# A change to a kernel

A Trainium2 kernel in raw Bass. Each change is traced through the code before it is run; then its result is given, and at the end why.

## The inputs

The reference program's inputs, by name, type and shape:

~~~text
x: float32 [6250, 256]
src: int32 [106250]
dst: int32 [106250]
L0_gnn_W_layer: float32 [256, 256]
L0_gnn_b_layer: float32 [256]
L0_gnn_w_a1: float32 [1, 256]
L0_gnn_b_a1: float32 [1]
L0_gnn_w_a2: float32 [1, 256]
L0_gnn_b_a2: float32 [1]
L0_mix_W_qkv: float32 [256, 768]
L0_mix_b_qkv: float32 [768]
L0_mix_W_out: float32 [256, 256]
L0_mix_b_out: float32 [256]
L0_ffn_router_w: float32 [8, 256]
L0_ffn_w1: float32 [8, 682, 256]
L0_ffn_w2: float32 [8, 256, 682]
L0_ffn_w3: float32 [8, 682, 256]
~~~

## The kernel

This version passes the check below. Parts that the changes do not touch are left out, as marked.

~~~python
from contextlib import ExitStack
import concourse.bass as bass
from concourse import mybir
ALU = mybir.AluOpType
ACT = mybir.ActivationFunctionType
AX = mybir.AxisListType
F32 = mybir.dt.float32
I32 = mybir.dt.int32
BF16 = mybir.dt.bfloat16
P = 128
N = 6250
C = 256
E = 106250
NT = 50
LAST = N - 48 * P
NB = 7
SW = NB * P
HEAD = 6 * P * P
ROWS6 = (E - HEAD) // P
REST6 = E - HEAD - ROWS6 * P
PAD0 = 64
NBK = 49
# ... lines 23 to 31 stand in the diff
FH = F // 2
FC = 6
FL = F - 5 * P
NE = 8
LATE = 2
MT = 106
SLOPE = 0.01
EPS = 1e-5
def build(nc, x, src, dst, w_h, w_hT, b_h, w_a, b_a, w_qkv, w_vT, b_qkv, w_out, b_out, b_cols, w_router, w13, w2, out):
    assert (E + NBK * 127) // P <= GT <= SW and ROWS6 < PAD0 and (2 * N + NE * 127) // P <= MT
    ctx = ExitStack()
    with ctx:
        def sem(name):
            return ctx.enter_context(nc.semaphore(name))
        psum_all = ctx.enter_context(nc.psum_tensor("psum", [P, 8 * 512], F32))
        def dram(name, shape, dt):
            return nc.dram_tensor(name, shape, dt).ap()
        table_d = dram("table", [DUMMY + 1, TW], F32)
# ... lines 50 to 52 left out
        xs_d = dram("expert_in", [MT * P, TW], F32)
        ACC_W, W2_W, W13_W = NT * TW, NE * FC * C, NE * 2 * 2 * F
        R1, R2, R3, R4 = 0, ACC_W, ACC_W + W2_W, ACC_W + W2_W + W13_W
        arena = ctx.enter_context(nc.sbuf_tensor("arena", [P, 52900], F32))
        at = {1: R1, 2: R2, 3: R3, 4: R4}
        ends = {1: R3, 2: R3, 3: R4, 4: 52900}
        def take(region, width, dt=F32, parts=P):
            a = at[region]
            at[region] += width
            assert at[region] <= ends[region], (region, dict(at))
            v = arena[0:parts, a:a + width]
            return v if dt == F32 else v.bitcast(dt)
# ... lines 65 to 67 left out
        ident, ones, before, iota = take(4, P), take(4, P), take(4, P), take(4, P)
# ... lines 69 to 71 left out
        shift = take(4, 1)
# ... lines 73 to 80 left out
        ohb, prod = arena[:, R1:R1 + GT], arena[:, R1 + GT:R1 + 2 * GT]
# ... lines 82 to 87 left out
        keys = take(1, SW, I32)
# ... lines 89 to 102 left out
        first = take(1, 2 * NT)
        edge = take(1, 2)
        bweight = take(1, 1)
# ... lines 106 to 112 left out
        psum = [psum_all[:, i * 512:(i + 1) * 512] for i in range(8)]
# ... lines 114 to 134 left out
        def S(name):
            name = carry.get(name, (name, 0))[0]
            if name not in s:
                s[name] = sem(name)
            return s[name]
        def after(name, value):
            return value + carry[name][1]
        def due(value):
            return not isinstance(value, int) or value > 0
        class Order:
            def __init__(self, eng, name):
                self.eng, self.name, self.n = eng, name, 0
# ... lines 147 to 150 left out
        def phase(eng, k):
            eng.drain().then_inc(S("stage_done"), 1)
            eng.wait_ge(S("stage_done"), 5 * k)
        QK, H0, VO0, A0 = 0, 2 * C, 3 * C, 4 * C
        wc = wcat.rearrange("p (k n) -> p k n", k=2)
        x_in = [take(2, C) for _ in range(2)]
        xn = [take(2, C) for _ in range(2)]
        xnt = [take(2, C) for _ in range(2)]
        qk = take(2, 2 * C)
        q2, q4, k2, kn, kn2 = (take(2, C) for _ in range(5))
        gt_sb = take(2, 2 * C)
        g1_row, bvo_row = take(2, C, parts=1), take(2, C, parts=1)
        hb = [take(2, TW) for _ in range(2)]
        base = [take(2, C) for _ in range(2)]
        q2t = [take(2, C) for _ in range(2)]
        b_col = take(2, 4)
        bo_row = take(2, C)
        mean_w = take(2, 8)
        lane_i = take(2, NT, I32)
        q2s, q4s, fac2 = (take(2, NT) for _ in range(3))
        fac = take(4, NT)
        st6, mv, rstd = take(2, 12), take(2, 2), take(2, 2)
        k2s, rk, rkv = take(2, 1), take(2, 1), take(2, 1)
        kscale = take(2, 2)
# ... lines 175 to 204 stand in the diff
        mix_q, mix_b = [m[:, 0:C] for m in mix_in], [m[:, C:2 * C] for m in mix_in]
        xn2 = [take(2, C) for _ in range(4)]
        xn2t = [take(2, C) for _ in range(2)]
        st2 = take(2, 6)
        mv2 = [take(2, 2) for _ in range(2)]
        std2 = [take(2, 2) for _ in range(2)]
        rden = take(2, NT)
        logits = take(4, NT * NE)
        restart(1)
# ... lines 214 to 221 left out
        etile_i = take(1, NE, I32)
# ... lines 223 to 228 left out
        xd = [[take(1, TW) for _ in range(2)] for _ in range(4)]
        restart(1)
        xs = [take(1, TW) for _ in range(2)]
        slot_gate = [take(1, 1) for _ in range(2)]
        unused = take(1, 1)
        slot_row = [take(1, 1, I32) for _ in range(2)]
# ... lines 235 to 241 left out
        def ds(i, n=1):
            return slice(i, i + n) if isinstance(i, int) else bass.ds(i, n)
# ... lines 244 to 250 left out
        def sort_sync(sp):
            sp.wait_ge(S("edges_cleared"), 1)
            for to, of in ((row_t, src), (col_t, dst)):
                sp.dma_start(to[:, 0:HEAD // P], of[0:HEAD].rearrange("(p t) -> p t", p=P)).then_inc(S("edges_in"), 16)
                sp.dma_start(to[0:ROWS6, HEAD // P:SW], of[HEAD:HEAD + ROWS6 * P].rearrange("(p t) -> p t", p=ROWS6))\
                    .then_inc(S("edges_in"), 16)
                sp.dma_start(to[ROWS6:ROWS6 + 1, HEAD // P:HEAD // P + REST6],
                             of[HEAD + ROWS6 * P:E].rearrange("(o t) -> o t", o=1)).then_inc(S("edges_in"), 16)
            for e in range(NE - LATE):
                sp.dma_start(w13_sb[:, e * 4 * F:(e + 1) * 4 * F], w13[:, e * 4 * F:(e + 1) * 4 * F]).then_inc(S("w13_in"), 16)
        def project_sync(sp):
            def ld(dst_, src_):
                sp.dma_start(dst_, src_).then_inc(S("weights_in"), 16)
            rows = "(k p) n -> p k n"
# ... lines 265 to 275 left out
            def step(i, b):
                if not (isinstance(i, int) and i >= NT):
                    if due(i - 1):
                        sp.wait_ge(S("base_ready"), i - 1)
                    sp.dma_start(x_in[b][:, :], x.rearrange("(t p) c -> t p c", p=P)[i] if isinstance(i, int)
                                 else x.rearrange("(t p) c -> t p c", p=P)[bass.ds(i, 1), :, :].rearrange("a p c -> (a p) c"))\
                        .then_inc(S(f"x_in{b}"), 16)
                if not (isinstance(i, int) and i < 2):
                    j = i - 2
                    def tile_of(t):
                        return t[j] if isinstance(j, int) else t[bass.ds(j, 1), :, :].rearrange("a p c -> (a p) c")
                    if due(j + 1):
                        sp.wait_ge(S("table_ready"), j + 1)
                    sp.dma_start(tile_of(table_d[0:NT * P, :].rearrange("(t p) c -> t p c", p=P)), hb[b][:, :]).then_inc(S(f"row_out{b}"), 16)
                    if due(j + 1):
                        sp.wait_ge(S("base_ready"), j + 1)
                    sp.dma_start(tile_of(base_d), base[b][:, :]).then_inc(S(f"row_out{b}"), 16)
                    if due(j + 1):
                        sp.wait_ge(S("q2t_ready"), j + 1)
                    sp.sem_inc(S("sync_steps"), 1)
                    sp.dma_start(tile_of(q2t_d), q2t[b][:, :]).then_inc(S(f"row_out{b}"), 16)
# ... lines 297 to 304 left out
            sp.dma_start(table_d[DUMMY:DUMMY + 1, :], zeros[0:1, 0:TW]).then_inc(S("cleared"), 16)
            sp.dma_start(out[NT * P:, :], zeros[:, 0:C]).then_inc(S("cleared"), 16)
            sp.dma_start(xs_d.rearrange("(p a r) c -> p a (r c)", p=P, r=2),
                         zeros.unsqueeze(1).to_broadcast([P, MT // 2, 2 * TW])).then_inc(S("cleared"), 16)
# ... lines 309 to 311 left out
        def project_tensor(pe):
            mm = nc.tensor.matmul
# ... lines 314 to 325 left out
            for j in range(2):
                last = mm(psum[4][:, 0:2], b_col[:, 2 + j:3 + j].to_broadcast([P, P]), wa_sb[:, 2 * j:2 * j + 2],
                          start=(j == 0), stop=(j == 1))
            last.then_inc(S("folded"), 1)
# ... lines 330 to 333 left out
            def step(i, b):
                if not (isinstance(i, int) and i >= NT):
# ... lines 336 to 339 left out
                    nc.tensor.transpose(psum[3][:, P:C], xn[b][:, P:C], ident[:, :]).then_inc(S("xnt_done"), 1)
# ... lines 341 to 350 left out
                    for c in range(2):
                        last = mm(psum[7][:, 0:2], xnt[b][:, c * P:(c + 1) * P], wc[:, c, A0:A0 + 2], start=(c == 0), stop=(c == 1))
                    last.then_inc(S("hv_done"), 1)
                if not (isinstance(i, int) and i < 1):
# ... lines 355 to 360 left out
                    nc.tensor.transpose(psum[4][:, P:C], q2[:, P:C], ident[:, :]).then_inc(S("q2t_done"), 1)
# ... lines 362 to 369 left out
                    for c in range(2):
                        last = mm(psum[6][:, C + c:C + c + 1], kn2[:, c * P:(c + 1) * P], ones[:, 0:1], start=False, stop=False,
                                  skip_group_check=True)
                    last.then_inc(S("sums_done"), 1)
# ... lines 374 to 379 left out
        def sort_scalar(act):
# ... lines 381 to 387 left out
            for k in range(8, 18):
                D = 1 << (k - 8)
                R = turn_r[0]
# ... lines 391 to 400 left out
                if D < P:
                    last = nc.scalar.activation(halves(R[:, 512:SW], D, 1), halves(rows_ps[:, 512:SW], D, 1), ACT.Copy)
                elif D == P:
                    last = nc.scalar.activation(R[:, 640:SW], rows_ps[:, 640:SW], ACT.Copy)
                elif D == 2 * P:
                    last = nc.scalar.activation(R[:, 640:SW], rows_ps[:, 640:SW], ACT.Copy)
                else:
                    last = nc.scalar.activation(R[:, 512:SW], rows_ps[:, 512:SW], ACT.Copy)
                last.then_inc(S("rows_lifted"), 1)
# ... lines 410 to 415 left out
        def project_scalar(act):
            a = nc.scalar.activation
            def step(i, b):
                if not (isinstance(i, int) and i >= NT):
# ... lines 420 to 422 left out
                    a(xnt[b][:, :], psum[3][:, 0:C], ACT.Copy).then_inc(S("xnt_ready"), 1)
                if not (isinstance(i, int) and i < 1):
# ... lines 425 to 444 left out
                    a(q2t[1 - b][:, :], psum[4][:, 0:C], ACT.Copy).then_inc(S("q2t_ready"), 1)
# ... lines 446 to 456 left out
        def project_vector(dve):
# ... lines 458 to 478 left out
            for m in range(2):
                last = v.tensor_scalar(bias[:, m * C:(m + 1) * C], bias[:, m * C:(m + 1) * C], mean_w[:, 4 + m:5 + m], None,
                                       ALU.subtract)
            for b in range(2):
                last = v.memset(hb[b][:, C:C + 1], 1.0)
            last.then_inc(S("wcat_ready"), 1)
# ... lines 485 to 546 left out
        def mix_tensor(pe):
            mm = nc.tensor.matmul
            pe.wait_ge(S("gt_copied"), 1)
            for ck in range(2):
                for cx in range(2):
                    mm(psum[1][:, ck * C:(ck + 1) * C], gt_sb[:, cx * C + ck * P:cx * C + ck * P + P], wc[:, cx, VO0:VO0 + C],
                       start=(cx == 0), stop=False)
                last = mm(psum[1][:, ck * C:(ck + 1) * C], g1_row[:, ck * P:(ck + 1) * P], bvo_row[:, :], start=False, stop=True)
            last.then_inc(S("kw_done"), 1)
        def mix_vector(dve):
# ... lines 557 to 572 left out
            o(v.tensor_scalar(fac2[:, :], fac2[:, :], 1e-12, None, ALU.max))
            dve.wait_ge(S("v_mix"), o.n)
            o(v.reciprocal(fac2[:, :], fac2[:, :]))
            dve.wait_ge(S("v_mix"), o.n)
            o(v.tensor_tensor(fac[:, :], fac[:, :], fac2[:, :], ALU.mult))
            dve.wait_ge(S("kw_done"), 1)
            for ck in range(2):
                last = v.tensor_scalar(kw_sb[:, ck * C:(ck + 1) * C], psum[1][:, ck * C:(ck + 1) * C], kscale[:, ck:ck + 1],
                                       float(N) ** -0.5, ALU.mult, ALU.mult)
# ... lines 582 to 588 stand in the diff
            nc.tensor.transpose(psum[0][0:NT, 2 * P:3 * P], a12.rearrange("p (t c) -> p t c", c=2)[:, :, 0], ident[:, :])\
                .then_inc(S("turned"), 1)
            pe.wait_ge(S("a2_least"), 1)
# ... lines 592 to 605 stand in the diff
                .then_inc(S("a2_least"), 1)
            dve.wait_ge(S("turned"), 1)
            v.tensor_copy(edge[0:NT, 0:1], psum[0][0:NT, 0:1])
            v.tensor_copy(edge[0:NT, 1:2], psum[0][0:NT, P:P + 1])
            o(v.tensor_copy(a1_rows[0:NT, :], psum[0][0:NT, 2 * P:3 * P]))
            dve.wait_ge(S("v_tables"), o.n)
            o(v.tensor_scalar(prod[0:NT, :], tile_f[0:NT, :], edge[0:NT, 1:2], None, ALU.is_lt))
            dve.wait_ge(S("v_tables"), o.n)
            o(v.scalar_tensor_tensor(ohb[0:NT, :], tile_f[0:NT, :], edge[0:NT, 0:1], prod[0:NT, :], ALU.is_ge, ALU.mult))
            dve.wait_ge(S("least_turned"), 1)
            o(v.tensor_reduce(small[0:1, 1:2], psum[7][0:1, 0:P], AX.X, ALU.min))
            dve.wait_ge(S("v_tables"), o.n)
            v.memset(prod[0:NT, 0:1], 0.0)
            v.tensor_tensor(prod[0:NT, 1:GT], ohb[0:NT, 1:GT], ohb[0:NT, 0:GT - 1], ALU.mult)
# ... lines 620 to 816 stand in the diff
            with eng.Fori(1, n // 2) as k:
                step(k * 2, 0)
                step(k * 2 + 1, 1)
            for i in range(n, n + lag):
                step(i, i % 2)
        def quads(eng, step, lag):
            for i in range(NT + lag):
                step(i, i % 4, i // 4)
        def route_sync(sp):
            sp.dma_start(router.rearrange("p (k n) -> p k n", k=2), w_router.rearrange("(k p) n -> p k n", p=P))\
                .then_inc(S("router_in"), 16)
            def step(i, j, k):
                if live(i, 0, NT):
                    if due(i - 3):
                        sp.wait_ge(S("x2_ready"), after("x2_ready", i - 3))
                    sp.dma_start(mix_in[j][:, :], tile_of(mix_d, i)).then_inc(S(f"mix_in{j}"), 16)
                if live(i, 3, NT):
                    sp.wait_ge(S("x2_ready"), after("x2_ready", i - 2))
                    sp.dma_start(tile_of(out[0:NT * P, :].rearrange("(t p) c -> t p c", p=P), i - 3), acc[:, ds((i - 3) * TW, C)]).then_inc(S("x2_out"), 16)
                if live(i, 5, NT):
                    place = (j - 5) % 4
                    sp.wait_ge(S("xn2_ready"), after("xn2_ready", i - 4))
                    sp.dma_start(tile_of(xn2_d, i - 5), xn2[place][:, :]).then_inc(S(f"xn2_out{place}"), 16)
# ... lines 840 to 843 left out
        def route_tensor(pe):
            mm = nc.tensor.matmul
            pe.wait_ge(S("router_in"), 16)
            def step(i, j, k):
                b = j % 2
                if live(i, 0, NT):
# ... lines 850 to 852 left out
                    for c in range(2):
                        last = mm(psum[b][:, 0:C], mix_q[j][:, c * P:(c + 1) * P], kw_sb[:, c * C:(c + 1) * C],
                                  start=(c == 0), stop=(c == 1))
                    last.then_inc(S("mix_done"), 1)
                if live(i, 5, NT):
# ... lines 858 to 861 left out
                    for c in range(2):
                        last = mm(psum[4 + bl][:, 0:NE], xn2t[bl][:, c * P:(c + 1) * P], router[:, c * NE:(c + 1) * NE],
                                  start=(c == 0), stop=(c == 1))
                    last.then_inc(S("logits_done"), 1)
                if live(i, 4, NT):
# ... lines 867 to 871 left out
                    nc.tensor.transpose(psum[2 + bt][:, P:C], xn2[(j - 4) % 4][:, P:C], ident[:, :]).then_inc(S("xn2_turned"), 1)
# ... lines 873 to 875 left out
            mm(psum[6][:, NE:2 * NE], before[:, :], tot[:, :], start=True, stop=True).then_inc(S("totals_done"), 1)
        def route_scalar(act):
            def step(i, j, k):
                b = j % 2
                if live(i, 2, NT):
                    t = i - 2
                    act.wait_ge(S("var2_ready"), t + 1)
                    nc.scalar.activation(std2[b][:, 1:2], std2[b][:, 0:1], ACT.Sqrt).then_inc(S("std2_ready"), 1)
                if live(i, 4, NT):
                    bt, t = (j - 4) % 2, i - 4
                    act.wait_ge(S("xn2_turned"), t + 1)
                    if due(t - 1):
                        act.wait_ge(S("logits_done"), after("logits_done", t - 1))
                    nc.scalar.activation(xn2t[bt][:, :], psum[2 + bt][:, 0:C], ACT.Copy).then_inc(S("xn2t_ready"), 1)
# ... lines 890 to 892 left out
            nc.scalar.activation(pz[:, 0:NT], pz[:, 0:NT], ACT.Exp).then_inc(S("exps_ready"), 1)
        def route_vector(dve):
# ... lines 895 to 901 left out
            def step(i, j, k):
                b = j % 2
                if live(i, 2, NT):
# ... lines 905 to 909 left out
                    v.bn_stats(st2[:, :], acc[:, ds(t * TW, C)]).then_inc(S("st_done"), 1)
# ... lines 911 to 921 left out
                if live(i, 1, NT):
                    t1 = i - 1
                    here = acc[:, ds(t1 * TW, C)]
# ... lines 925 to 934 left out
                if live(i, 6, NT):
                    bl, tl = (j - 6) % 2, i - 6
                    dve.wait_ge(S("logits_done"), after("logits_done", tl + 1))
                    v.tensor_copy(logits[:, ds(tl * NE, NE)], psum[4 + bl][:, 0:NE]).then_inc(S("logits_ready"), 1)
                if live(i, 3, NT):
# ... lines 940 to 943 left out
                    turn = t3 // 4 if isinstance(i, int) else (k if j == 3 else k - 1)
                    if not isinstance(i, int) or turn > 0:
                        dve.wait_ge(S(f"xn2_out{place}"), after(f"xn2_out{place}", turn * 16))
                    v.tensor_scalar(xn2[(j - 3) % 4][:, :], acc[:, ds(t3 * TW, C)], mv2[bt][:, 0:1], std2[bt][:, 0:1],
                                    ALU.subtract, ALU.mult).then_inc(S("xn2_ready"), 1)
# ... lines 949 to 952 left out
            def step(ins):
                o(ins)
                dve.wait_ge(S("v_route"), o.n)
# ... lines 956 to 975 left out
            v.tensor_tensor(pz[:, 0:NT], top[:, NT:2 * NT], top[:, 0:NT], ALU.subtract).then_inc(S("exponents_ready"), 1)
# ... lines 977 to 987 left out
            for e in range(NE):
                last = v.tensor_tensor_scan(incl.rearrange("p (t e) -> p t e", e=NE)[:, :, e], ones[:, 0:2 * NT],
# ... lines 990 to 1028 left out
        def dispatch_sync(sp):
            piece = NE * FC * C // (NFULL // 4)
            def step(i, j):
                if not (isinstance(i, int) and i < 4):
                    if due((i - j) * 8):
                        sp.wait_ge(S(f"sent{j}"), (i - j) * 8)
                for k in range(2):
                    sp.dma_start(xd[j][k][:, 0:C], tile_of(xn2_d, i)).then_inc(S(f"xd_in{j}"), 16)
                if j == 1 and not (isinstance(i, int) and i < 4):
                    late = LATE * 4 * F // (NFULL // 4 - 1)
                    part = ds((i - 5) * (late // 4) + (NE - LATE) * 4 * F, late)
                    sp.dma_start(w13_sb[:, part], w13[:, part]).then_inc(S("w13_in"), 16)
                if j == 3:
                    part = ds((i - 3) * (piece // 4), piece)
                    sp.dma_start(w2_sb[:, part], w2[:, part]).then_inc(S("w2_in"), 16)
# ... lines 1044 to 1046 left out
            def step(i, j):
                if not (isinstance(i, int) and i < 4):
                    if due((i - j) * 8):
                        dve.wait_ge(S(f"sent{j}"), (i - j) * 8)
                nc.vector.tensor_copy(xd[j][0][:, C:TW], fv[:, 0, ds(i), :].rearrange("p a c -> p (a c)"))
                nc.vector.tensor_copy(xd[j][1][:, C:TW], fv[:, 1, ds(i), :].rearrange("p a c -> p (a c)"))\
                    .then_inc(S("fields_ready"), 1)
            fours(dve, step, 0)
        def dispatch_pool(pool):
            def step(i, j):
                pool.wait_ge(S(f"xd_in{j}"), (i - j) * 8 + 32)
                pool.wait_ge(S("fields_ready"), i + 1)
                n = lanes(i)
                for k in range(2):
                    pool.indirect_dma_start(xs_d[:, :], bass.IndirectOffsetOnAxis(ap=pos_i[0:n, k * NT + i:k * NT + i + 1], axis=0),
                                            xd[j][k][0:n, :], None).then_inc(S(f"sent{j}"), 16)
# ... lines 1063 to 1066 left out
            def step(i, b):
                if live(i, 0, MT):
                    if due(i - 1):
                        sp.wait_ge(S("fields_taken"), i - 1)
                    sp.dma_start(xs[b][:, :], tile_of(xs_d.rearrange("(t p) c -> t p c", p=P), i)).then_inc(S(f"xs_in{b}"), 16)
            pairs(sp, step, 0, MT)
        def experts_tensor(pe):
            mm = nc.tensor.matmul
            pe.wait_ge(S("w13_in"), 16 * (NE - LATE + NFULL // 4 - 1))
            pe.wait_ge(S("w2_in"), 16 * (NFULL // 4))
            def turn(i, b):
                pe.wait_ge(S(f"xs_in{b}"), after(f"xs_in{b}", (i - b) * 8 + 16))
                if due(i):
                    pe.wait_ge(S("xst_ready"), after("xst_ready", i))
                nc.tensor.transpose(psum[0][:, 0:P], xs[b][:, 0:P], ident[:, :])
                nc.tensor.transpose(psum[0][:, P:C], xs[b][:, P:C], ident[:, :]).then_inc(S("xs_turned"), 1)
            def hidden(i, b, h, e):
                if due(i):
                    pe.wait_ge(S(f"gg{h}_ready"), after(f"gg{h}_ready", i))
                for m in range(2):
                    for c in range(2):
                        last = mm(psum[1 + 2 * h + m][:, 0:FH], xst[b][:, c * P:(c + 1) * P],
                                  w13_sb[:, bass.ds(e * (4 * F) + (c * 2 * F + m * F + h * FH), FH)],
                                  start=(c == 0), stop=(c == 1))
                last.then_inc(S(f"hidden{h}_done"), 1)
            def step(i, b):
# ... lines 1093 to 1098 left out
                if live(i, 1, MT):
# ... lines 1100 to 1106 left out
                    nc.tensor.transpose(psum[6][0:FL, P:2 * P], gg[1 - b][:, 5 * P:F], ident[:, :]).then_inc(S("gg_turned"), 1)
# ... lines 1108 to 1111 left out
                if live(i, 1, MT):
# ... lines 1113 to 1117 left out
                    for c in range(FC):
                        n = P if c < FC - 1 else FL
                        last = mm(psum[7][:, 0:C], ggt[1 - b][0:n, c * P:(c + 1) * P],
# ... lines 1121 to 1200 left out
            def step(i, b):
                pool.wait_ge(S("fields_taken"), i + 1)
                pool.wait_ge(S("yo_ready"), after("yo_ready", i + 1))
                if due(i):
                    pool.wait_ge(S(f"added{1 - b}"), after(f"added{1 - b}", (i + b) * 8))
                pool.sem_inc(S("pool_steps"), 1)
                pool.indirect_dma_start(out[:, :], bass.IndirectOffsetOnAxis(ap=slot_row[b][:, 0:1], axis=0), yo[b][:, :], None,
                                        compute_op=ALU.add).then_inc(S(f"added{b}"), 16)
# ... lines 1209 to 1228 left out
        def sort_vector(dve):
# ... lines 1230 to 1241 left out
            for j in range(7):
                last = v.tensor_scalar(bits_i[:, j:j + 1], lane_ci[:, :], j, 1, ALU.logical_shift_right, ALU.bitwise_and)
# ... lines 1244 to 1323 left out
            for k in range(8, 18):
                D = 1 << (k - 8)
# ... lines 1326 to 1506 left out
~~~

## The check

Each version is built for the chip and then run in the instruction-level simulator with its race detector on. The run must end, and the outputs must be finite and agree with the reference within bounds. A version can fail by a data race, a semaphore race, a deadlock, NaN or inf, wrong values, a read of memory that it has not written, or a refusal by the build. The simulator fills memory that was never written with NaN and refuses most reads of bytes that still belong to an earlier tile.

## Change 1, to the kernel above

~~~diff
--- before.py
+++ after.py
@@ -23,9 +23,9 @@
 LAST_KEY = 63 * 256 + 127
 KEY_BASE = 1 << 14
 GT = 880
-G = 4
+G, H = 8, 4
 NG = GT // G
-RING = 8
+RING = 10
 TW = C + 2
 DUMMY = NT * P
 F = 682
@@ -175,30 +175,32 @@
         kw_sb = take(4, 2 * C)
         a1_rows = take(2, P)
         a1t_at = at[4]
-        a1t, same = take(4, GT), take(4, GT)
-        bt_i = take(4, GT, I32)
-        tile_f, tile_i = same, bt_i
+        level = take(4, 2 * GT + 1)
+        a1t, m_all = level[:, 0:GT], level[:, GT:2 * GT + 1]
+        same = take(4, GT)
+        bt_i = take(4, GT // 2, I32)
+        tile_f, tile_i = same, level[:, GT:2 * GT].bitcast(I32)
+        bt_f = take(2, GT, I32, parts=1)
         restart(2)
         acc = arena[:, R1:R1 + ACC_W]
         col_all = take(2, GT, I32)
-        lane_all = take(2, GT, I32)
+        rows = take(2, RING * H * TW)
+        rows_in = [rows[:, j * H * TW:(j + 1) * H * TW] for j in range(RING)]
         lane_row = take(2, GT // 2, BF16)
         iota_b = take(2, P // 2, BF16)
+        nb_c = [take(2, G + 1) for _ in range(2)]
+        a2s = [take(2, G) for _ in range(2)]
+        tile_max, lin, rise = take(2, G), take(2, G), take(2, G)
+        score, leaky, zarg = take(2, G), take(2, G), take(2, G)
+        rel = take(2, G)
+        wexp = [take(2, G) for _ in range(2)]
+        alpha = [take(2, G) for _ in range(3)]
         at[5], ends[5] = R3 + (NE - LATE) * 4 * F, R4
-        rows_in = [take(2, G * TW) for _ in range(RING - 2)] + [take(5, G * TW) for _ in range(2)]
-        hot = [take(5, G * P // 2, BF16) for _ in range(RING)]
-        masked = [take(2, G * P) for _ in range(2)]
-        member = [take(2, G * P) for _ in range(2)]
-        weight = [take(2, G * P), take(5, G * P)]
-        a2s = [take(2, G) for _ in range(2)]
-        tile_max = take(2, G)
-        nb = [take(2, G) for _ in range(2)]
-        lin = take(2, G)
-        lb = [take(2, 2 * G + 1) for _ in range(2)]
-        dm0, dm = take(2, G), take(2, G)
-        alpha = [take(2, G) for _ in range(RING)]
-        score, leaky, zarg = take(2, G), take(2, G), take(2, G)
-        wexp = [take(2, G) for _ in range(2)]
+        hot = [take(5, G * P // 2, BF16) for _ in range(3)]
+        masked = [take(5, H * P) for _ in range(2)]
+        member = [take(5, H * P) for _ in range(2)]
+        weight = [take(5, H * P) for _ in range(2)]
+        lane_all = masked[0][:, 0:GT // 2].bitcast(I32), masked[1][:, 0:GT // 2].bitcast(I32)
         at[4] = a1t_at
         restart(2)
         mix_in = [take(2, 2 * C) for _ in range(4)]
@@ -582,7 +584,7 @@
             last.then_inc(S("kw_ready"), 1)
         def tables_tensor(pe):
             mm = nc.tensor.matmul
-            H = GT // 2
+            HW = GT // 2
             pe.wait_ge(S("kw_ready"), 1)
             nc.tensor.transpose(psum[0][0:NT, 0:P], first[:, 0:NT], ident[:, :])
             nc.tensor.transpose(psum[0][0:NT, P:2 * P], first[:, NT:2 * NT], ident[:, :])
@@ -592,14 +594,14 @@
             nc.tensor.transpose(psum[7][0:1, 0:P], small[:, 0:1], ident[:, :]).then_inc(S("least_turned"), 1)
             pe.wait_ge(S("tables_ready"), 1)
             for h in range(2):
-                mm(psum[1 + h][:, 0:H], ones[0:NT, :], prod[0:NT, h * H:(h + 1) * H], start=True, stop=True)
-                mm(psum[3 + h][:, 0:H], a1_rows[0:NT, :], ohb[0:NT, h * H:(h + 1) * H], start=True, stop=True)
-                mm(psum[5 + h][0:1, 0:H], bweight[0:NT, :], ohb[0:NT, h * H:(h + 1) * H], start=True, stop=True)
+                mm(psum[1 + h][:, 0:HW], ones[0:NT, :], prod[0:NT, h * HW:(h + 1) * HW], start=True, stop=True)
+                mm(psum[3 + h][:, 0:HW], a1_rows[0:NT, :], ohb[0:NT, h * HW:(h + 1) * HW], start=True, stop=True)
+                mm(psum[5 + h][0:1, 0:HW], bweight[0:NT, :], ohb[0:NT, h * HW:(h + 1) * HW], start=True, stop=True)
             mm(psum[0][:, 0:1], ones[0:1, :], small[0:1, 2:3], start=True, stop=True).then_inc(S("tables_done"), 1)
         def tables_vector(dve):
             v = nc.vector
             o = Order(dve, "v_tables")
-            H = GT // 2
+            HW = GT // 2
             o(v.tensor_copy(tile_f[:, :], tile_i[:, :]))
             o(v.tensor_scalar(bweight[:, :], lane_i[:, 0:1], -1.0, float(NT - 1), ALU.mult, ALU.add))
             v.tensor_reduce(small[:, 0:1], a12.rearrange("p (t c) -> p t c", c=2)[:, :, 1], AX.X, ALU.min)\
@@ -620,197 +622,254 @@
             v.tensor_scalar(small[0:1, 2:3], small[0:1, 1:2], -1.0, 1.0, ALU.mult, ALU.add).then_inc(S("tables_ready"), 1)
             dve.wait_ge(S("tables_done"), 1)
             for h in range(2):
-                v.tensor_copy(same[:, h * H:(h + 1) * H], psum[1 + h][:, 0:H])
-                v.tensor_copy(a1t[:, h * H:(h + 1) * H], psum[3 + h][:, 0:H])
-                v.tensor_scalar(bt_i[0:1, h * H:(h + 1) * H], psum[5 + h][0:1, 0:H], -float(TW), float((NT - 1) * TW),
-                                ALU.mult, ALU.add)
-            v.tensor_copy(shift[:, :], psum[0][:, 0:1])
-        def steady(eng, step, lag):
-            for i in range(NG + lag):
-                step(i, i % RING, i // RING)
+                v.tensor_copy(same[:, h * HW:(h + 1) * HW], psum[1 + h][:, 0:HW])
+                v.tensor_copy(a1t[:, h * HW:(h + 1) * HW], psum[3 + h][:, 0:HW])
+                o(v.tensor_scalar(bt_f[0:1, h * HW:(h + 1) * HW], psum[5 + h][0:1, 0:HW], -float(TW), float((NT - 1) * TW),
+                                  ALU.mult, ALU.add))
+            o(v.tensor_copy(shift[:, :], psum[0][:, 0:1]))
+            dve.wait_ge(S("v_tables"), o.n)
+            pairs_of = bt_f.rearrange("o (t k) -> o t k", k=2)
+            o(v.tensor_scalar(bt_i[0:1, :], pairs_of[:, :, 1], 14, None, ALU.logical_shift_left))
+            o(v.memset(m_all[:, 0:1], 0.0))
+            dve.wait_ge(S("v_tables"), o.n)
+            o(v.tensor_tensor(bt_i[0:1, :], bt_i[0:1, :], pairs_of[:, :, 0], ALU.bitwise_or))
+            dve.wait_ge(S("v_tables"), o.n)
         def live(i, lag, n=NG):
             return not isinstance(i, int) or 0 <= i - lag < n
         def gather_pool(pool):
             pool.wait_ge(S("cols_ready"), 1)
-            def step(i, j, k):
-                if live(i, 0):
-                    if due((i - RING + 1) * G):
-                        pool.wait_ge(S("product_done"), (i - RING + 1) * G)
-                    for q in range(G):
-                        t = i * G + q
-                        pool.indirect_dma_start(rows_in[j][:, q * TW:(q + 1) * TW], None, table_d[:, :],
-                                                bass.IndirectOffsetOnAxis(ap=col_all[:, t:t + 1], axis=0))\
-                            .then_inc(S(f"rows_in{j}"), 16)
-            steady(pool, step, 0)
+            for u in range(2 * NG):
+                j = u % RING
+                if u >= RING:
+                    pool.wait_ge(S("product_done"), (u - RING + 1) * H)
+                for q in range(H):
+                    t = u * H + q
+                    pool.indirect_dma_start(rows_in[j][:, q * TW:(q + 1) * TW], None, table_d[:, :],
+                                            bass.IndirectOffsetOnAxis(ap=col_all[:, t:t + 1], axis=0))\
+                        .then_inc(S(f"rows_in{j}"), 16)
         def gather_tensor(pe):
             mm = nc.tensor.matmul
-            def step(i, j, k):
-                if live(i, 2):
-                    b, t = j % 2, i - 2
-                    pe.wait_ge(S("shift_ready"), t + 1)
-                    pe.wait_ge(S("member_ready"), t + 1)
-                    if due(t - 1):
-                        pe.wait_ge(S("z_ready"), t - 1)
-                    for q in range(G):
-                        last = mm(psum[2 + b][:, 2 * q:2 * q + 2], member[b][:, q * P:(q + 1) * P], lb[b][:, q:q + G + 2:G + 1],
-                                  start=True, stop=True)
-                    last.then_inc(S("edge_done"), 1)
-                if live(i, 4):
-                    b, g, t = j % 2, (j - 4) % RING, i - 4
-                    for q in range(G):
-                        pe.wait_ge(S("weight_ready"), t * G + q + 1)
-                        if due((t - 1) * G + q + 1):
-                            pe.wait_ge(S("acc_done"), (t - 1) * G + q + 1)
-                        mm(psum[4 + q][:, 0:C + 1], weight[b][:, q * P:(q + 1) * P], rows_in[g][:, q * TW:q * TW + C + 1],
-                           start=True, stop=True).then_inc(S("product_done"), 1)
-                if live(i, 0):
-                    b = j % 2
-                    if due(i - 1):
-                        pe.wait_ge(S("member_ready"), i - 1)
-                    for q in range(G):
-                        pe.wait_ge(S("masked_ready"), i * G + q + 1)
-                        last = nc.tensor.transpose(psum[b][:, q * P:(q + 1) * P], masked[b][:, q * P:(q + 1) * P], ident[:, :])
-                    last.then_inc(S("masked_turned"), 1)
-            steady(pe, step, 4)
+            def turn(g, h):
+                if g >= 1:
+                    pe.wait_ge(S("member_ready"), 2 * (g - 1) + h + 1)
+                    pe.wait_ge(S("max_done"), 2 * (g - 1) + h + 1)
+                for q in range(H):
+                    pe.wait_ge(S("masked_ready"), g * G + h * H + q + 1)
+                    last = nc.tensor.transpose(psum[h][:, q * P:(q + 1) * P], masked[h][:, q * P:(q + 1) * P], ident[:, :])
+                last.then_inc(S("masked_turned"), 1)
+            def product(g, h):
+                for q in range(H):
+                    t = g * G + h * H + q
+                    pe.wait_ge(S("weight_ready"), t + 1)
+                    if t >= H:
+                        pe.wait_ge(S("acc_done"), t - H + 1)
+                    mm(psum[4 + q][:, 0:C + 1], weight[h][:, q * P:(q + 1) * P],
+                       rows_in[(2 * g + h) % RING][:, q * TW:q * TW + C + 1], start=True, stop=True)\
+                        .then_inc(S("product_done"), 1)
+            def levels(g):
+                pe.wait_ge(S("shift_ready"), g + 1)
+                if g >= 2:
+                    pe.wait_ge(S("z_ready"), g - 1)
+                for q in range(G):
+                    t = g * G + q
+                    if q % H == 0:
+                        pe.wait_ge(S("member_ready"), 2 * g + q // H + 1)
+                    last = mm(psum[2 + g % 2][:, 2 * q:2 * q + 2], member[q // H][:, q % H * P:(q % H + 1) * P],
+                              level[:, t:t + GT + 2:GT + 1], start=True, stop=True)
+                last.then_inc(S("edge_done"), 1)
+            for i in range(NG + 1):
+                if i < NG:
+                    turn(i, 0)
+                if i >= 1:
+                    product(i - 1, 0)
+                if i < NG:
+                    turn(i, 1)
+                if i >= 1:
+                    product(i - 1, 1)
+                if i < NG:
+                    levels(i)
         def gather_scalar(act):
             a = nc.scalar.activation
-            def step(i, j, k):
-                if live(i, 0):
-                    act.wait_ge(S("hot_ready"), i + 1)
-                    if due(i - 1):
-                        act.wait_ge(S("masked_turned"), i - 1)
-                    for q in range(G):
-                        a(masked[j % 2][:, q * P:(q + 1) * P], hot[j][:, q * P:(q + 1) * P], ACT.Copy,
-                          scale=a2s[j % 2][:, q:q + 1]).then_inc(S("masked_ready"), 1)
-                if live(i, 3):
-                    b, t = (j - 3) % 2, i - 3
-                    act.wait_ge(S("z_ready"), t + 1)
-                    if due((t - 1) * G):
-                        act.wait_ge(S("weight_ready"), (t - 1) * G)
-                    a(wexp[b][:, :], zarg[:, :], ACT.Exp).then_inc(S("wexp_ready"), 1)
-                    act.wait_ge(S("wexp_ready"), t + 1)
-                    if due((t - 1) * G):
-                        act.wait_ge(S("product_done"), (t - 1) * G)
-                    for q in range(G):
-                        a(weight[b][:, q * P:(q + 1) * P], hot[(j - 3) % RING][:, q * P:(q + 1) * P], ACT.Copy,
-                          scale=wexp[b][:, q:q + 1]).then_inc(S("weight_ready"), 1)
-                if live(i, 1):
-                    b = (j - 1) % 2
-                    act.wait_ge(S("max_done"), i)
-                    if due(i - 2):
-                        act.wait_ge(S("edge_done"), i - 2)
-                    a(member[b][:, :], psum[b][:, :], ACT.Sign).then_inc(S("member_ready"), 1)
-                    act.wait_ge(S("dm_ready"), i)
-                    if due((i - RING) * G):
-                        act.wait_ge(S("acc_done"), (i - RING) * G)
-                    a(alpha[(j - 1) % RING][:, :], dm[:, :], ACT.Exp).then_inc(S("alpha_ready"), 1)
-            steady(act, step, 3)
+            def mask(g, h):
+                if h == 0:
+                    act.wait_ge(S("hot_ready"), g + 1)
+                    act.wait_ge(S("a2s_ready"), g + 1)
+                if g >= 1:
+                    act.wait_ge(S("masked_turned"), 2 * (g - 1) + h + 1)
+                for q in range(H):
+                    r = h * H + q
+                    a(masked[h][:, q * P:(q + 1) * P], hot[g % 3][:, r * P:(r + 1) * P], ACT.Copy,
+                      scale=a2s[g % 2][:, r:r + 1]).then_inc(S("masked_ready"), 1)
+            def weigh(g, h):
+                if h == 0:
+                    act.wait_ge(S("z_ready"), g + 1)
+                    if g >= 2:
+                        act.wait_ge(S("weight_ready"), (g - 1) * G)
+                    a(wexp[g % 2][:, :], zarg[:, :], ACT.Exp).then_inc(S("wexp_ready"), 1)
+                    act.wait_ge(S("wexp_ready"), g + 1)
+                if g >= 1:
+                    act.wait_ge(S("product_done"), (g - 1) * G + (h + 1) * H)
+                for q in range(H):
+                    r = h * H + q
+                    a(weight[h][:, q * P:(q + 1) * P], hot[g % 3][:, r * P:(r + 1) * P], ACT.Copy,
+                      scale=wexp[g % 2][:, r:r + 1]).then_inc(S("weight_ready"), 1)
+            def members(g, h):
+                act.wait_ge(S("max_done"), 2 * g + h + 1)
+                if g >= 1:
+                    act.wait_ge(S("edge_done"), g)
+                a(member[h][:, :], psum[h][:, :], ACT.Sign).then_inc(S("member_ready"), 1)
+            def fade(g):
+                act.wait_ge(S("rise_ready"), g + 1)
+                if g >= 1:
+                    act.wait_ge(S("alpha_ready"), g)
+                a(rel[:, :], rise[:, :], ACT.Relu).then_inc(S("rel_ready"), 1)
+                act.wait_ge(S("rel_ready"), g + 1)
+                if g >= 3:
+                    act.wait_ge(S("acc_done"), (g - 2) * G)
+                a(alpha[g % 3][:, :], rel[:, :], ACT.Exp, scale=-1.0).then_inc(S("alpha_ready"), 1)
+            for i in range(NG + 1):
+                if i < NG:
+                    mask(i, 0)
+                if i >= 1:
+                    weigh(i - 1, 0)
+                if i < NG:
+                    mask(i, 1)
+                if i >= 1:
+                    weigh(i - 1, 1)
+                if i < NG:
+                    members(i, 0)
+                    members(i, 1)
+                    fade(i)
         def gather_vector(dve):
             v = nc.vector
             v.tensor_scalar(col_all[:, :], keys[:, 0:GT], 8191, None, ALU.bitwise_and).then_inc(S("cols_ready"), 1)
-            v.tensor_scalar(lane_all[:, :], keys[:, 0:GT], 13, 255, ALU.logical_shift_right, ALU.bitwise_and)\
-                .then_inc(S("lanes_ready"), 1)
-            v.memset(nb[1][:, :], 0.0)
-            v.memset(lb[1][:, :], 0.0)
+            for h in range(2):
+                v.tensor_scalar(lane_all[h], keys[:, h * GT // 2:(h + 1) * GT // 2], 13, 255, ALU.logical_shift_right,
+                                ALU.bitwise_and).then_inc(S("lanes_ready"), 1)
             v.tensor_copy(iota_b[:, :], iota[:, :])
-            dve.wait_ge(S("lanes_ready"), 1)
-            v.memset(acc[:, :], 0.0).then_inc(S("acc_cleared"), 1)
-            v.tensor_copy(lane_row[:, :], lane_all[:, :]).then_inc(S("acc_cleared"), 1)
-            dve.wait_ge(S("acc_cleared"), 2)
-            def exponents(i, j, part):
-                if not live(i, 3):
-                    return
-                b, t = (j - 3) % 2, i - 3
-                pm = psum[2 + b][:, 0:2 * G].rearrange("p (q c) -> p q c", c=2)
-                if part == 0:
-                    gv = rows_in[(j - 3) % RING].rearrange("p (q c) -> p q c", c=TW)
-                    dve.wait_ge(S("edge_done"), t + 1)
-                    if due(t):
-                        dve.wait_ge(S("wexp_ready"), t)
-                    v.tensor_tensor(score[:, :], pm[:, :, 0], gv[:, :, C + 1], ALU.add).then_inc(S("z_steps"), 1)
-                elif part == 1:
-                    dve.wait_ge(S("z_steps"), t * 2 + 1)
-                    v.scalar_tensor_tensor(leaky[:, :], score[:, :], SLOPE, score[:, :], ALU.mult, ALU.max).then_inc(S("z_steps"), 1)
-                else:
-                    dve.wait_ge(S("z_steps"), t * 2 + 2)
-                    v.tensor_tensor(zarg[:, :], leaky[:, :], pm[:, :, 1], ALU.subtract).then_inc(S("z_ready"), 1)
-            def add(i, j, q, columns):
-                if not live(i, 5):
-                    return
-                t = i - 5
-                if q == 0:
-                    dve.wait_ge(S("alpha_ready"), t + 1)
-                dve.wait_ge(S("product_done"), t * G + q + 1)
-                if due(t * G + q):
-                    dve.wait_ge(S("acc_done"), t * G + q)
-                here = acc[:, bass.ds(columns[q], C + 1)]
-                v.scalar_tensor_tensor(here, here, alpha[(j - 5) % RING][:, q:q + 1], psum[4 + q][:, 0:C + 1],
+            v.memset(nb_c[1][:, G:G + 1], 0.0).then_inc(S("lanes_ready"), 1)
+            dve.wait_ge(S("lanes_ready"), 3)
+            for h in range(2):
+                v.tensor_copy(lane_row[:, h * GT // 2:(h + 1) * GT // 2], lane_all[h]).then_inc(S("lane_rows"), 1)
+            dve.wait_ge(S("lane_rows"), 2)
+            held = []
+            def pick(g):
+                if g >= 3:
+                    dve.wait_ge(S("weight_ready"), (g - 2) * G)
+                v.tensor_tensor(hot[g % 3].rearrange("p (q r) -> p q r", q=G),
+                                iota_b.unsqueeze(1).to_broadcast([P, G, P]),
+                                lane_row[:, g * G:(g + 1) * G].unsqueeze(2).to_broadcast([P, G, P]), ALU.is_equal)\
+                    .then_inc(S("hot_ready"), 1)
+            def a2_of(g):
+                j = 2 * g % RING
+                return rows[:, j * H * TW:(j + 2) * H * TW].rearrange("p (q c) -> p q c", c=TW)[:, :, C + 1]
+            def offsets(g):
+                for h in range(2):
+                    j = (2 * g + h) % RING
+                    dve.wait_ge(S(f"rows_in{j}"), (2 * g + h) // RING * (16 * H) + 16 * H)
+                if g >= 2:
+                    dve.wait_ge(S("masked_ready"), (g - 1) * G)
+                v.tensor_scalar(a2s[g % 2][:, :], a2_of(g), shift[:, :], 0.5, ALU.add, ALU.max).then_inc(S("a2s_ready"), 1)
+            def edges_of(g):
+                return psum[2 + g % 2][:, 0:2 * G].rearrange("p (q c) -> p q c", c=2)
+            def scores(g):
+                dve.wait_ge(S("edge_done"), g + 1)
+                if g >= 1:
+                    dve.wait_ge(S("wexp_ready"), g)
+                v.tensor_tensor(score[:, :], edges_of(g)[:, :, 0], a2_of(g), ALU.add).then_inc(S("z_steps"), 1)
+            def slopes(g):
+                dve.wait_ge(S("z_steps"), g * 2 + 1)
+                v.scalar_tensor_tensor(leaky[:, :], score[:, :], SLOPE, score[:, :], ALU.mult, ALU.max).then_inc(S("z_steps"), 1)
+            def exponents(g):
+                dve.wait_ge(S("z_steps"), g * 2 + 2)
+                v.tensor_tensor(zarg[:, :], leaky[:, :], edges_of(g)[:, :, 1], ALU.subtract).then_inc(S("z_ready"), 1)
+            def fetch(g):
+                _, held[:] = nc.values_load_multi_w_load_instructions(
+                    bt_i[0:1, g * H:(g + 1) * H], engines=(dve.engine,), min_val=0, max_val=(1 << 28) - 1,
+                    skip_runtime_bounds_check_because="the table holds pairs of first columns of buckets")
+            def add(g, r):
+                t = g * G + r
+                if r == 0:
+                    dve.wait_ge(S("alpha_ready"), g + 1)
+                dve.wait_ge(S("product_done"), t + 1)
+                if t >= 1:
+                    dve.wait_ge(S("acc_done"), t)
+                pair = held[r // 2]
+                here = arena[:, bass.ds((pair & 16383) if r % 2 == 0 else (pair >> 14), C + 1)]
+                v.scalar_tensor_tensor(here, here, alpha[g % 3][:, r:r + 1], psum[4 + r % H][:, 0:C + 1],
                                        ALU.mult, ALU.add).then_inc(S("acc_done"), 1)
-            def step(i, j, k):
-                columns = None
-                if live(i, 0):
-                    b = j % 2
-                    dve.wait_ge(S(f"rows_in{j}"), k * (16 * G) + 16 * G)
-                    if due((i - 1) * G):
-                        dve.wait_ge(S("masked_ready"), (i - 1) * G)
-                    gv = rows_in[j].rearrange("p (q c) -> p q c", c=TW)
-                    v.tensor_scalar(a2s[b][:, :], gv[:, :, C + 1], shift[:, :], 0.5, ALU.add, ALU.max)
-                    if due((i - RING + 1) * G):
-                        dve.wait_ge(S("weight_ready"), (i - RING + 1) * G)
-                    v.tensor_tensor(hot[j].rearrange("p (q r) -> p q r", q=G),
-                                    iota_b.unsqueeze(1).to_broadcast([P, G, P]),
-                                    lane_row[:, ds(i * G, G)].unsqueeze(2).to_broadcast([P, G, P]), ALU.is_equal)\
-                        .then_inc(S("hot_ready"), 1)
-                if live(i, 5):
-                    _, columns = nc.values_load_multi_w_load_instructions(
-                        bt_i[0:1, ds((i - 5) * G, G)], engines=(dve.engine,), min_val=0, max_val=(NT - 1) * TW,
-                        skip_runtime_bounds_check_because="the table holds first columns of buckets")
-                add(i, j, 0, columns)
-                exponents(i, j, 0)
-                if live(i, 1):
-                    b, t = (j - 1) % 2, i - 1
-                    if due(t - 1):
-                        dve.wait_ge(S("edge_done"), t - 1)
-                    v.tensor_copy(lb[b][:, 0:G], a1t[:, ds(t * G, G)])
-                add(i, j, 1, columns)
-                exponents(i, j, 1)
-                if live(i, 1):
-                    dve.wait_ge(S("masked_turned"), t + 1)
-                    if due(t):
-                        dve.wait_ge(S("nb_steps"), t)
-                    v.tensor_reduce(tile_max[:, :], psum[b].rearrange("p (q r) -> p q r", q=G)[:, :, :], AX.X, ALU.max)\
-                        .then_inc(S("max_done"), 1)
-                exponents(i, j, 2)
-                add(i, j, 2, columns)
-                if live(i, 1):
-                    dve.wait_ge(S("max_done"), t + 1)
-                    if due(t):
-                        dve.wait_ge(S("lin_steps"), t)
-                    v.tensor_tensor_scan(nb[b][:, :], same[:, ds(t * G, G)], tile_max[:, :], nb[1 - b][:, G - 1:G],
-                                         ALU.mult, ALU.max).then_inc(S("nb_steps"), 1)
-                    if due(t):
-                        dve.wait_ge(S("shift_ready"), t)
-                    if due(t - 1):
-                        dve.wait_ge(S("dm_steps"), t - 1)
-                    v.tensor_copy(lb[b][:, G:G + 1], lb[1 - b][:, 2 * G:2 * G + 1])
-                    dve.wait_ge(S("nb_steps"), t + 1)
-                    v.scalar_tensor_tensor(lin[:, :], nb[b][:, :], shift[:, :], a1t[:, ds(t * G, G)],
-                                           ALU.subtract, ALU.add).then_inc(S("lin_steps"), 1)
-                add(i, j, 3, columns)
-                if live(i, 1):
-                    dve.wait_ge(S("lin_steps"), t + 1)
-                    v.scalar_tensor_tensor(lb[b][:, G + 1:2 * G + 1], lin[:, :], SLOPE, lin[:, :], ALU.mult, ALU.max)\
-                        .then_inc(S("shift_ready"), 1)
-                    dve.wait_ge(S("shift_ready"), t + 1)
-                    if due(t):
-                        dve.wait_ge(S("dm_ready"), t)
-                    v.tensor_tensor(dm0[:, :], lb[b][:, G:2 * G], lb[b][:, G + 1:2 * G + 1], ALU.subtract)\
-                        .then_inc(S("dm_steps"), 1)
-                    dve.wait_ge(S("dm_steps"), t + 1)
-                    if due(t):
-                        dve.wait_ge(S("alpha_ready"), t)
-                    v.tensor_tensor(dm[:, :], dm0[:, :], same[:, ds(t * G, G)], ALU.mult).then_inc(S("dm_ready"), 1)
-            steady(dve, step, 5)
+            def heights(g, h):
+                dve.wait_ge(S("masked_turned"), 2 * g + h + 1)
+                if g >= 1 and h == 0:
+                    dve.wait_ge(S("nb_steps"), g)
+                v.tensor_reduce(tile_max[:, h * H:(h + 1) * H], psum[h].rearrange("p (q r) -> p q r", q=H)[:, :, :], AX.X, ALU.max)\
+                    .then_inc(S("max_done"), 1)
+            def running(g):
+                dve.wait_ge(S("max_done"), 2 * g + 2)
+                if g >= 1:
+                    dve.wait_ge(S("lin_steps"), g)
+                v.tensor_tensor_scan(nb_c[g % 2][:, 1:G + 1], same[:, g * G:(g + 1) * G], tile_max[:, :], nb_c[1 - g % 2][:, G:G + 1],
+                                     ALU.mult, ALU.max).then_inc(S("nb_steps"), 1)
+            def lines(g):
+                dve.wait_ge(S("nb_steps"), g + 1)
+                if g >= 1:
+                    dve.wait_ge(S("shift_ready"), g)
+                v.scalar_tensor_tensor(lin[:, :], nb_c[g % 2][:, 1:G + 1], shift[:, :], a1t[:, g * G:(g + 1) * G],
+                                       ALU.subtract, ALU.add).then_inc(S("lin_steps"), 1)
+            def tops(g):
+                dve.wait_ge(S("lin_steps"), g + 1)
+                v.scalar_tensor_tensor(m_all[:, 1 + g * G:1 + (g + 1) * G], lin[:, :], SLOPE, lin[:, :], ALU.mult, ALU.max)\
+                    .then_inc(S("shift_ready"), 1)
+            def rises(g):
+                dve.wait_ge(S("shift_ready"), g + 1)
+                if g >= 1:
+                    dve.wait_ge(S("rel_ready"), g)
+                v.tensor_tensor(rise[:, :], m_all[:, 1 + g * G:1 + (g + 1) * G], m_all[:, g * G:(g + 1) * G], ALU.subtract)\
+                    .then_inc(S("rise_ready"), 1)
+            pick(0)
+            for i in range(NG + 2):
+                if i < NG:
+                    offsets(i)
+                if 1 <= i <= NG:
+                    scores(i - 1)
+                if i >= 2:
+                    add(i - 2, 4)
+                if 1 <= i <= NG:
+                    slopes(i - 1)
+                if i >= 2:
+                    add(i - 2, 5)
+                if 1 <= i <= NG:
+                    exponents(i - 1)
+                if i >= 2:
+                    add(i - 2, 6)
+                    add(i - 2, 7)
+                if i + 1 < NG:
+                    pick(i + 1)
+                if i == 0:
+                    v.memset(acc[:, :], 0.0).then_inc(S("acc_cleared"), 1)
+                if 1 <= i <= NG:
+                    fetch(i - 1)
+                if i < NG:
+                    heights(i, 0)
+                if i == 1:
+                    dve.wait_ge(S("acc_cleared"), 1)
+                if 1 <= i <= NG:
+                    add(i - 1, 0)
+                if i < NG:
+                    heights(i, 1)
+                if 1 <= i <= NG:
+                    add(i - 1, 1)
+                if i < NG:
+                    running(i)
+                if 1 <= i <= NG:
+                    add(i - 1, 2)
+                if i < NG:
+                    lines(i)
+                if 1 <= i <= NG:
+                    add(i - 1, 3)
+                if i < NG:
+                    tops(i)
+                    rises(i)
         def pairs(eng, step, lag, n=NT):
             step(0, 0)
             step(1, 1)
~~~

### Trace

1. Hunks in order.
- Constants: `G` 4→8, new `H = 4`, `RING` 8→10, so `NG` = 110 groups of 8 tiles, gathered as 220 units of 4.
- Buffers: `level` (1761 words) holds `a1t` and `m_all`; `bt_i` shrinks to 440; `tile_i` moves onto `level`; `bt_f` is new; `rows` has 10 slots; `hot` and `alpha` have 3; `masked`, `member` and `weight` are indexed by half; `lane_all` lies on `masked`.
- `tables_*`: local `H` becomes `HW`; two bucket columns are packed into one word of `bt_i`.
- Pool: ring per unit of four.
- PE: `turn`, `product`, `levels`; banks 0/1, 4-7, 2/3.
- ACT: `mask`, `weigh`, `members`, `fade`; new `rel_ready`, consumes `rise_ready`.
- DVE: a new schedule over `NG + 2` trips; new `a2s_ready`, `lane_rows`, `rise_ready`; `dm_*` and `lb` go.

2. Space. Region 2 runs from 12900 to 25188, 12288 words. The gather set is 880+10320+440+64+18+16+24+24+8+16+24 = 11834, which fits by 454 words. Region 5 is 41556 to 47012, 5456 words: `hot` 3×512, then 3×2×512, gives 4608. Region 4 grows by 441 words and the earlier region 2 set by 880; their totals rest on left-out takes, so no overflow can be shown.

3. `level`. Do the two moving columns line up? `level[:, t:t + GT + 2:GT + 1]` selects t and t+881. Word 881+t is `m_all[t+1]`, which `tops` writes at `1 + g * G`. For t = 879 the slice ends at 1761, the exact width. `m_all[:, 0:1]` shares a word with `tile_i`, but `tile_i` is read by the first `tensor_copy` into `tile_f`, long before the memset. `tile_f` is overwritten by `same` only after `tables_done`.

4. Packing. `bt_f` is written by `o(...)` and `dve.wait_ge(S("v_tables"), o.n)` precedes the shift; another wait precedes the OR, and a third follows it. The largest column is 49×258 = 12642 < 16384; shifted by 14 it is about 207 million, below 2^28. Does fp32 arithmetic round it? The Trainium skill's DVE operand page says logical shifts and bitwise ops are exact on the 32-bit lane. `pair & 16383` gives the even tile and `pair >> 14` the odd; `R1` is 0, so `arena` indices equal `acc` indices. Later DMA into `rows` overlays `bt_f`, but `cols_ready` follows the last wait. Closed.

5. Are the held pairs right? At trip i, `add(i-2, 4..7)` runs before `fetch(i-1)`, so it uses words 2 and 3 of group i-2. Then `add(i-1, 0..3)` uses words 0 and 1 of group i-1. At i = 111 no fetch occurs and group 109 remains held. Correct.

6. Ring. Unit 10 waits for `product_done` 4, that is unit 0; unit 219 waits for 840, unit 209. Slot counts: `(2g+h)//10*64+64`; group 5 waits for 128 on slot 0. The next round is issued only after the products, so increments of two rounds do not mix. `a2_of` reads the ring too: `scores(g)` → `z_steps` → `exponents` → `z_ready` → `weigh` → `weight_ready` → `product_done` orders that read before the refill. `2*g % 10` is even, at most 8, so eight rows are contiguous.

7. Startup. `lane_all` is written on `masked`; `lanes_ready` reaches 3 (two extracts, the memset) and the copies to `lane_row` reach `lane_rows` 2 before `pick(0)`. ACT writes `masked` only after `hot_ready` 1 and `a2s_ready` 1. `nb_c[1][:, G:G+1]` is zeroed before `running(0)` reads it. `acc` is cleared at trip 0, after both reads of `keys`, and `acc_cleared` is awaited before `add(0, 0)`.

8. Deadlock by hand. Trip 0: `mask(0,h)` → `turn(0,h)` → `heights(0,h)` → max_done 2 → `running`, `lines`, `tops`, `rises`; members reach 2, `levels(0)` gives edge_done 1, `fade(0)` gives alpha_ready 1. Trip 1: `scores(0)` meets edge_done 1, z_ready becomes 1, `weigh(0,0)` gives weight_ready 4, PE does `turn(1,0)` and `product(0,0)`. `add(0,0..3)` proceed; `product(0,1)` at t=7 wants acc_done 4, which `add(0,3)` gives. `tops(1)` follows, then `levels(1)`. Trip 2: `product(1,0)` at t=11 wants acc_done 8, already supplied by `add(0,7)` before `heights(2,0)`. `pick(3)` wants weight_ready 8, present. Trip 110 has no turn; products 872..879 wait at most for acc_done 876, supplied by `add(109,3)`. No cycle appears.

9. PSUM. Bank h: `turn(g,h)` waits for `member_ready` and `max_done` at 2(g-1)+h+1; ACT's Sign waits for the DVE reduce through `max_done`. Can ACT and DVE meet in one bank? The reduce on bank h for g+1 needs a new `masked_turned`, which needs the member read done. Bank 2+g%2: `levels(g)` waits for z_ready g-1, so `exponents(g-2)` is over. Bank 4+q: `acc_done >= t-3` covers tile t-4. The initial use follows all the table reads.

10. SBUF reuse. `a2s`: masked_ready (g-1)·8 covers group g-2. `hot[g%3]`: weight_ready (g-2)·8 covers g-3 and its earlier mask. `masked[h]`: masked_turned 2(g-1)+h+1. `member`: edge_done g. `weight[h]`: product_done (g-1)·8+(h+1)·4 is the last product of that half. `alpha[g%3]`: acc_done (g-2)·8. `zarg`: wexp_ready g. `rise`: rel_ready g. `tile_max`: nb_steps g at h=0, which also covers the initial operand of `running(g)`. `lin`: shift_ready g. Same-engine read-after-write pairs each have their wait, `rel_ready`, `wexp_ready`, `lin_steps` and `shift_ready` among them.

11. Values. The factor `same` is gone from the exponent: does `alpha` spoil a new bucket? In a bucket the running max only grows and `a1t` is constant, so rise ≥ 0 and exp(-rise) is the old factor. At a bucket's first tile `acc` is zero, and Relu keeps `alpha` in (0, 1], so the product is zero. Tiles past the end go to column 12642, bucket 49, outside the 49 real ones, and stay finite.

12. Left-out lines: the `carry` table could name a gather semaphore whose final count changed, as `member_ready` did; nothing printed says so. Semaphores grow by about four names.

13. Weighing. No printed line yields a certain fault. The remaining exposure is region space, the carry counts and how the builder takes the masked and shifted register offsets. The riskiest new access is the vector read of `a2_of(g)` in the ring beside Pool's refill, closed by the `z_ready` → `weight_ready` → `product_done` chain. The forecast is a pass.

Verdict before the run: it passes the check (chance of passing: 77 in 100).

### Result

The version passed the check. It also gave the right result on a Trainium2 chip.

## Why change 1 passed

A near version failed with a data race:

~~~text
PsumBankConflict: PSUM bank conflict (core 0): Activation READ(psum) and the earlier DVE READ(psum) both use PSUM bank 0, partitions 0-31, and nothing orders them: the earlier instruction is DVE instruction #1203 and engine Activation is only synchronized with DVE instructions through #1200.
Prior Instruction I-4936 : DVE TensorReduce wait:S[masked_turned]>=1 out=[dt.float32@arena_set+24638:[[52900, 128], [1, 4]]] in=[dt.float32@psum_set:[[4096, 128], [128, 4], [1, 128]]] op=AluOpType.max axis=AxisListType.X  update:S[max_done]++1
[cut]
~~~

From that version to this one:

~~~diff
--- before.py
+++ after.py
@@ -715,5 +715,5 @@
                       scale=wexp[g % 2][:, r:r + 1]).then_inc(S("weight_ready"), 1)
             def members(g, h):
-                act.wait_ge(S("masked_turned"), 2 * g + h + 1)
+                act.wait_ge(S("max_done"), 2 * g + h + 1)
                 if g >= 1:
                     act.wait_ge(S("edge_done"), g)
~~~

The easiest place to break is the sharing of PSUM banks 0 and 1. After `turn(g, h)` fills bank `h`, two engines read it whole: DVE in `heights` with `tensor_reduce`, and ACT in `members` with `ACT.Sign`. Neither read changes data, yet the PSUM page of the Trainium skill counts two engines on one bank and quadrant as a collision, reads against reads included.

The line that keeps them apart is `act.wait_ge(S("max_done"), 2 * g + h + 1)`. The reduce increments `max_done` when it completes, so Sign follows it. The next reduce of that bank needs a new `masked_turned`, and `turn` waits for `member_ready` before overwriting. The cycle is closed on both sides.

The near version waits on `masked_turned` there, which releases both readers at once. Its message shows this: the earlier instruction is I-4936, a `TensorReduce` that waits for `masked_turned` at 1 and updates `max_done`, hence `heights(0, 0)`. The ACT read's instruction is cut off; it is likely `members(0, 0)`. ACT was synchronized with DVE only through #1200, while the reduce is #1203. Message and skill page agree on the rule.

The trace in hindsight. The forecast was right. Step 9 decided it, by ordering Sign behind the reduce through `max_done`. Two false details, neither affecting the verdict. Step 7: "after both reads of `keys`"; three instructions read it, one for `col_all` and two for `lane_all`. Step 12: "whose final count changed, as `member_ready` did"; it ended at 220 before (one per 220 groups) and ends at 220 now (two per 110). The semaphore count in step 12 holds: `rel_ready`, `a2s_ready`, `lane_rows`, `rise_ready`, `rows_in8` and `rows_in9` appear, and `dm_steps` and `dm_ready` go, so the printed net growth is four. The region 4 total and the `carry` doubt in steps 2 and 12 rested on left-out lines; the pass settles both, and the register offsets of step 13. The message's address 24638 for `tile_max` equals 12900 + 11738, agreeing with step 2's layout.

To carry over. When a change reschedules two engines that both read one PSUM bank, check that the second reader waits on the first reader's completion and not only on the producer; two reads of one bank and quadrant already conflict.
